# A change to a kernel

A Trainium2 kernel in Tile for eight cores. Each change is traced through the code before it is run; then its result is given, and at the end why.

## The inputs

From the reference program:

~~~python
kernel_name = 'mk_adj_resnorm_d4_adj_r2_f84c0d'
~~~

The reference program's inputs, by name, type and shape, before any split over the cores:

~~~text
x: bfloat16 [4096, 128]
adj: bfloat16 [4096, 4096]
L0_gnn_w_global: bfloat16 [1]
L0_gnn_w_local: bfloat16 [4096]
L0_gnn_W_agg: bfloat16 [128, 128]
L1_gnn_H_v: bfloat16 [128, 1]
L2_gnn_W1: bfloat16 [128, 16]
L2_gnn_W2: bfloat16 [16, 128, 128]
L2_gnn_b: bfloat16 [16, 128]
L3_gnn_W: bfloat16 [128, 128]
L3_gnn_b: bfloat16 [128]
~~~

## The kernel

This version passes the check below.

~~~python
import concourse.bass as bass
from concourse import mybir
from concourse.masks import make_identity
AF = mybir.ActivationFunctionType
OP = mybir.AluOpType
AX = mybir.AxisListType
ET = mybir.EngineType
BF = mybir.dt.bfloat16
F32 = mybir.dt.float32
I32 = mybir.dt.int32
EPS = 1e-5
RING = ("core_a", "core_b", "hbm")
SUM_LO, SUM_HI = 0.007, 8000.0
POOL_MUL = ((0, 1, 2), (0, 1, 2))
DVE_MUL = ((), (3, 4))
SPLIT_Z = (0, 1, 2, 3, 4)
GATHER = "R p q f -> S p R q f"
def input_shard_spec():
    return {"adj": (RING, None), "L0_gnn_w_local": (RING,)}
def kernel(tc, ins, outs):
    nc = tc.nc
    pid = nc.sync.partition_id()
    with tc.sbuf_pool(name="const", bufs=1) as cp, tc.sbuf_pool(name="work", bufs=1) as wk, \
            tc.psum_pool(name="psum", bufs=1) as pp:
        with tc.manual_schedule():
            body(tc, nc, pid, ins, outs, cp, wk, pp)
def body(tc, nc, pid, ins, outs, cp, wk, pp):
    x, adj, out = ins["x"], ins["adj"], outs[0]
    act, dve, pool, pe, sp = nc.scalar, nc.vector, nc.gpsimd, nc.tensor, nc.sync
    A = cp.tile([128, 8, 4, 512], BF, name="A")
    AT = cp.tile([128, 32, 512], BF, name="AT")
    MK = cp.tile([128, 2, 32, 256], BF, name="MK")
    ZE = cp.tile([128, 2, 32, 256], BF, name="ZE")
    xs = cp.tile([128, 16, 2, 128], BF, name="xs")
    xo = cp.tile([128, 4, 128], BF, name="xo")
    sc_all = cp.tile([128, 2, 8, 2], F32, name="sc_all")
    x1_all = cp.tile([128, 2, 8, 2, 129], BF, name="x1_all")
    z_all = cp.tile([128, 2, 8, 2, 129], BF, name="z_all")
    def as_rows(t):
        return t[:].rearrange("p h r q f -> p (h r q f)")[:, 0:4096].rearrange(
            "p (h r q f) -> p h r q f", h=2, r=8, q=2)
    x3_all, o_all = as_rows(x1_all), as_rows(z_all)
    scf32 = ZE[:, 1].rearrange("p t i -> p (t i)").bitcast(F32)
    base = scf32[:, 2048:2560].rearrange("p (b f) -> p b f", b=4)
    sB = scf32[:, 2560:3072]
    wagg = cp.tile([128, 128], BF, name="wagg")
    w1 = cp.tile([128, 16], BF, name="w1")
    w2 = cp.tile([128, 16, 128], BF, name="w2")
    b2 = cp.tile([16, 128], BF, name="b2")
    w3 = cp.tile([128, 128], BF, name="w3")
    hb = cp.tile([128, 128], BF, name="hb")
    b3 = cp.tile([128, 128], BF, name="b3")
    wl = cp.tile([128, 4], BF, name="wl")
    wg = cp.tile([128, 1], BF, name="wg")
    def bank(i, shape, dt, name):
        return pp.tile(shape, dt, name=name, tag=f"b{i}")
    def blocks(h):
        return (2 * h, 2 * h + 1)
    def cols(h):
        return slice(256 * h, 256 * h + 256)
    xr = x.rearrange("(u p q) f -> p u q f", u=16, q=2)
    ar = adj.rearrange("(h p q) j -> p h q j", h=2, q=2)
    def load_a(r, c0=0, c1=512):
        for h in range(2):
            eng = act if h and r == 0 else sp
            eng.dma_start(out=A[:, r, 2 * h:2 * h + 2, c0:c1], in_=ar[:, h, :, 512 * r + c0:512 * r + c1])
    def load_x(u0, u1):
        sp.dma_start(out=xs[:, u0:u1], in_=xr[:, u0:u1])
    load_a(0, 0, 256)
    load_a(0, 256, 512)
    act.preload_act_table_set("natural_log_exp_and_others")
    load_a(1)
    load_x(0, 4)
    sp.dma_start(out=wl[:].rearrange("p (h q) -> p h q", h=2),
                 in_=ins["L0_gnn_w_local"].rearrange("(h p q) -> p h q", h=2, q=2))
    sp.dma_start(out=wg[:], in_=ins["L0_gnn_w_global"][:].partition_broadcast(128))
    load_a(2)
    load_x(4, 8)
    load_a(3)
    load_x(8, 12)
    load_a(4)
    load_x(12, 16)
    load_a(5)
    load_a(6)
    load_a(7)
    sp.dma_start(out=xo[:].rearrange("p (h q) f -> p h q f", h=2),
                 in_=x[bass.ds(pid * 512, 512), :].rearrange("(h p q) f -> p h q f", h=2, q=2))
    sp.dma_start(out=wagg[:], in_=ins["L0_gnn_W_agg"][:, :])
    sp.dma_start(out=hb[:], in_=ins["L1_gnn_H_v"][:, :].rearrange("f o -> (o f)").partition_broadcast(128))
    sp.dma_start(out=w3[:], in_=ins["L3_gnn_W"][:, :])
    sp.dma_start(out=w1[:], in_=ins["L2_gnn_W1"][:, :])
    sp.dma_start(out=b2[:], in_=ins["L2_gnn_b"][:, :])
    sp.dma_start(out=b3[:], in_=ins["L3_gnn_b"][:].partition_broadcast(128))
    sp.dma_start(out=w2[:], in_=ins["L2_gnn_W2"].rearrange("k c f -> c k f"))
    idb = cp.tile([128, 128], BF, name="idb")
    idf = cp.tile([128, 128], F32, name="idf")
    ones = cp.tile([128, 128], F32, name="ones")
    ones_b = cp.tile([128, 1], BF, name="ones_b")
    epst = cp.tile([128, 1], F32, name="epst")
    x1b = wk.tile([128, 4, 129], BF, name="x1b")
    zb = wk.tile([128, 4, 129], BF, name="zb")
    dve.memset(ZE[:, 0, 0:2], 0.0)
    dve.memset(ones[:], 1.0)
    dve.memset(epst[:], EPS)
    make_identity(nc, idb[:])
    make_identity(nc, idf[:])
    pool.memset(ones_b[:], 1.0)
    pool.memset(x1b[:, :, 128:129], 1.0)
    pool.memset(zb[:, :, 128:129], 1.0)
    def keep_clock(n, i, src):
        warm = bank(i, [128, 512], F32, "warm")
        for _ in range(n):
            pe.matmul(warm[:], lhsT=src[:, 0:128], rhs=src, start=True, stop=True)
    keep_clock(5, 1, ZE[:, 0, 0:2, :].rearrange("p t i -> p (t i)"))
    with tc.collective(replica_groups=[list(range(8))], sems=10,
                       shared_outs=[sc_all[:], x1_all[:], z_all[:]]) as cc:
        sems = iter(cc.sems)
        def send(dst, src, pat=GATHER):
            sem = next(sems)
            inc = cc.remote_dma_broadcast_einops(dst, src, remote_sem=sem, repeat=pat)
            return lambda: cc.wait_inc(sem, inc, acquire=[dst])
        def ln_stats(y, bs, name):
            n = len(bs)
            st = wk.tile([128, n, 6], F32, name=name + "st")
            mv = wk.tile([128, n, 2], F32, name=name + "mv")
            rs = wk.tile([128, n], F32, name=name + "rs")
            nm = wk.tile([128, n], F32, name=name + "nm")
            for i, b in enumerate(bs):
                dve.bn_stats(st[:, i], y[:, b])
            for i in range(n):
                dve.bn_aggr(mv[:, i], st[:, i])
            return mv, rs, nm
        def ln_rstd(mv, rs):
            act.activation(rs[:], mv[:, :, 1], AF.Ln, bias=epst[:, 0:1])
            act.activation(rs[:], rs[:], AF.Exp, scale=-0.5)
        def ln_shift(mv, rs, nm):
            dve.scalar_tensor_tensor(nm[:], mv[:, :, 0], -1.0, rs[:], OP.mult, OP.mult)
        def ln_apply(dst, y, bs, rs, nm, engines):
            for i, b in enumerate(bs):
                e = engines[i]
                if e == "a":
                    act.activation(dst(b), y[:, b], AF.Identity, scale=rs[:, i:i + 1], bias=nm[:, i:i + 1])
                else:
                    eng = dve if e == "v" else pool
                    eng.tensor_scalar(dst(b), y[:, b], rs[:, i:i + 1], nm[:, i:i + 1], OP.mult, OP.add)
        sg = wk.tile([128, 5], F32, name="sg")
        s = wk.tile([128, 4], F32, name="s")
        s2 = wk.tile([128, 4], F32, name="s2")
        hc = wk.tile([128, 128], F32, name="hc")
        hm = wk.tile([128, 1], F32, name="hm")
        gb = wk.tile([128, 512], BF, name="gb")
        w3T = wk.tile([128, 128], BF, name="w3T")
        y = wk.tile([128, 4, 128], F32, name="y")
        g_ps = bank(0, [128, 512], F32, "g_ps")
        def slots(u):
            t = 16 * (u % 2) + 2 * (u // 2)
            return slice(t, t + 2)
        def transposes(u):
            p = bank(4 + u % 4, [128, 2, 4, 128], BF, "tp")
            for q in range(2):
                for b in range(4):
                    pe.transpose(p[:, q, b, :], A[:, u // 2, b, 256 * (u % 2) + q:256 * (u % 2) + 256:2], idb[:])
            dst = AT[:, slots(u)].rearrange("p k (b i) -> p k b i", b=4)
            if u < 15:
                act.copy(dst, p[:])
            else:
                act.copy(dst[:, 0], p[:, 0])
                dve.tensor_copy(dst[:, 1], p[:, 1])
        def layer0(u):
            for q in range(2):
                pe.matmul(g_ps[:], lhsT=xs[:, u, q, :], rhs=AT[:, slots(u)][:, q, :],
                          start=(u == 0 and q == 0), stop=(u == 15 and q == 1))
        def mask(u):
            grp = slots(u).start // 4
            for h in range(2):
                mk, at = MK[:, h, slots(u)], AT[:, slots(u), cols(h)]
                if grp in POOL_MUL[h] + DVE_MUL[h]:
                    dve.tensor_scalar(mk, at, 0.0, None, OP.not_equal)
                else:
                    dve.tensor_scalar(mk, at, 0.0, -1.0, OP.is_equal, OP.mult)
        for u in range(16):
            transposes(u)
            if u >= 2:
                layer0(u - 2)
            if 2 <= u <= 14:
                mask(u - 2)
            if u == 5:
                dve.tensor_scalar(sg[:, 0:4], wl[:], -1.0, 87.0, OP.mult, OP.min)
                dve.tensor_scalar(sg[:, 4:5], wg[:], -1.0, 87.0, OP.mult, OP.min)
            if u == 7:
                act.activation(sg[:], sg[:], AF.Exp)
            if u == 8:
                dve.tensor_scalar(sg[:], sg[:], 1.0, None, OP.add)
                dve.reciprocal(sg[:], sg[:])
                dve.tensor_scalar(s[:], sg[:, 0:4], sg[:, 4:5], None, OP.mult)
                dve.tensor_scalar(s2[:], s[:], -1.0, 2.0, OP.mult, OP.add)
            if u == 10:
                ps = bank(1, [128, 512], F32, "ps")
                for b in range(4):
                    pe.transpose(ps[:, 128 * b:128 * b + 128], s[:, b:b + 1].to_broadcast([128, 128]), idf[:])
            if u == 11:
                act.copy(sB, ps[:])
        for b in range(4):
            pool.tensor_scalar(base[:, b], xo[:, b], s2[:, b:b + 1], 0.0, OP.mult, OP.add)
        layer0(14)
        layer0(15)
        x1f = wk.tile([128, 4, 128], F32, name="x1f")
        sco = wk.tile([128, 4], F32, name="sco")
        junk = wk.tile([128, 4, 128], BF, name="junk")
        sraw = wk.tile([128, 4], F32, name="sraw")
        pa = [bank(1 + h, [128, 2, 128], F32, f"pa{h}") for h in range(2)]
        scf = sc_all[:].rearrange("p h r q -> p (h r q)")
        def gate(h):
            dve.tensor_tensor(gb[:, cols(h)], g_ps[:, cols(h)], sB[:, cols(h)], OP.mult)
            for q in range(2):
                b = 2 * h + q
                pe.matmul(pa[h][:, q], lhsT=gb[:, b * 128:(b + 1) * 128], rhs=wagg[:],
                          start=(q == 0), stop=True, skip_group_check=True)
        def stats0(h):
            dve.scalar_tensor_tensor(y[:, 2 * h:2 * h + 2], pa[h][:], 0.0, base[:, 2 * h:2 * h + 2], OP.max, OP.add)
            return ln_stats(y, blocks(h), f"l0{h}")
        def scores(h, mv, rs):
            ln_rstd(mv, rs)
            for b in blocks(h):
                dve.tensor_tensor_reduce(junk[:, b], y[:, b], hc[:], 1.0, 0.0, OP.mult, OP.add, sraw[:, b:b + 1])
            dve.tensor_tensor(sco[:, 2 * h:2 * h + 2], sraw[:, 2 * h:2 * h + 2], rs[:], OP.mult)
            return send(sc_all[:, h], sco[:, 2 * h:2 * h + 2], "R p q -> S p R q")
        def rows1(h, mv, rs, nm, engines):
            ln_shift(mv, rs, nm)
            ln_apply(lambda b: x1b[:, b, 0:128], y, blocks(h), rs, nm, engines)
            return send(x1_all[:, h], x1b[:, 2 * h:2 * h + 2])
        def logits(h, g):
            for t in range(4 * g, 4 * g + 4):
                at = AT[:, t].rearrange("p (h i) -> p h i", h=2)
                if g in SPLIT_Z:
                    dve.tensor_scalar(ZE[:, h, t], at[:, h], scf[:, t:t + 1], 60.0, OP.mult, OP.min)
                elif h == 0:
                    dve.tensor_scalar(ZE[:, :, t], at, scf[:, t:t + 1], 60.0, OP.mult, OP.min)
        def exps(h, g):
            ze = ZE[:, h, 4 * g:4 * g + 4]
            act.activation(ze, ze, AF.Exp)
        def mul_mask(eng, h, g):
            ze = ZE[:, h, 4 * g:4 * g + 4]
            eng.tensor_tensor(ze, ze, MK[:, h, 4 * g:4 * g + 4], OP.mult)
        gate(0)
        gate(1)
        dve.tensor_reduce(hm[:], hb[:], AX.X, OP.add)
        dve.tensor_scalar(hm[:], hm[:], 1.0 / 128, None, OP.mult)
        dve.tensor_scalar(hc[:], hb[:], hm[:, 0:1], None, OP.subtract)
        tw = bank(3, [128, 128], BF, "tw")
        pe.transpose(tw[:], w3[:], idb[:])
        act.copy(w3T[:], tw[:])
        keep_clock(14, 4, AT[:, 0, :])
        ln0 = stats0(0)
        w_sc = [scores(0, *ln0[:2])]
        w_x1 = [rows1(0, *ln0, "va")]
        w_sc[0]()
        ln1 = stats0(1)
        logits(0, 0)
        w_sc.append(scores(1, *ln1[:2]))
        exps(0, 0)
        w_x1.append(rows1(1, *ln1, "vv"))
        w_x1[0]()
        w_sc[1]()
        w_x1[1]()
        for h, ln in enumerate((ln0, ln1)):
            ln_apply(lambda b: x1f[:, b], y, blocks(h), ln[1], ln[2], "pp")
        x2b = wk.tile([128, 4, 128], BF, name="x2b")
        x2f = wk.tile([128, 4, 128], F32, name="x2f")
        x3b = wk.tile([128, 4, 128], BF, name="x3b")
        x3f = x1f
        ob = wk.tile([128, 4, 128], BF, name="ob")
        y2 = wk.tile([128, 4, 128], F32, name="y2")
        y3 = y4 = y2
        rec = wk.tile([128, 4], F32, name="rec")
        nT = wk.tile([16, 512], BF, name="nT")
        x2T = wk.tile([128, 512], BF, name="x2T")
        yb = wk.tile([128, 512], BF, name="yb")
        base3 = wk.tile([128, 4, 128], F32, name="base3")
        rsum = wk.tile([128, 4], F32, name="rsum")
        okq = wk.tile([128, 2, 2], BF, name="okq")
        oki = wk.tile([1, 1], I32, name="oki")
        u_sb = wk.tile([128, 4, 4, 256], BF, name="u_sb")
        node = wk.tile([128, 2, 16], BF, name="node")
        x1v = x1_all[:].rearrange("p h r q f -> p (h r q) f")
        zv = z_all[:].rearrange("p h r q f -> p (h r q) f")
        x3v = x3_all.rearrange("p h r q f -> p (h r q) f")
        num = [bank(h, [128, 2, 256], F32, f"num{h}") for h in range(2)]
        started = set()
        def attend(src, h, gs, stop=False):
            for g in gs:
                for t in range(4 * g, 4 * g + 4):
                    for q in range(2):
                        pe.matmul(num[h][:, q, 0:129], lhsT=src[:, h, t, 128 * q:128 * q + 128], rhs=x1v[:, t, :],
                                  start=(h not in started), stop=(stop and g == gs[-1] and t % 4 == 3), skip_group_check=True)
                        started.add(h)
        def row_sums(h):
            rc, sm = rec[:, 2 * h:2 * h + 2], num[h][:, :, 128]
            dve.tensor_scalar(rc, sm, 1e-30, None, OP.max)
            dve.tensor_scalar(okq[:, h], sm, SUM_LO, None, OP.is_ge)
            dve.reciprocal(rc, rc)
            dve.scalar_tensor_tensor(okq[:, h], sm, SUM_HI, okq[:, h], OP.is_le, OP.mult)
        def count_ok(h):
            for q in range(2):
                pe.matmul(ck[:], lhsT=ones_b[:], rhs=okq[:, h, q:q + 1],
                          start=(h == 0 and q == 0), stop=(h == 1 and q == 1), skip_group_check=True)
        def residual1(h):
            for q in range(2):
                b = 2 * h + q
                dve.scalar_tensor_tensor(y2[:, b], num[h][:, q, 0:128], rec[:, b:b + 1], x1f[:, b], OP.mult, OP.add)
        def x2_t(h):
            tp = bank(3, [128, 256], BF, "tp2")
            for q in range(2):
                pe.transpose(tp[:, q * 128:(q + 1) * 128], x2b[:, 2 * h + q], idb[:])
            dve.tensor_copy(x2T[:, cols(h)], tp[:])
        def nodes(h):
            nd = bank(3, [128, 2, 16], F32, "nd")
            for q in range(2):
                c = 256 * h + 128 * q
                pe.matmul(nd[:, q], lhsT=x2T[:, c:c + 128], rhs=w1[:], start=(q == 0), stop=True, skip_group_check=True)
            dve.tensor_copy(node[:], nd[:])
        spreads = {}
        def spread(h, g):
            nb = spreads[h, g] = bank(4 + g % 3, [128, 4, 256], BF, "nb")
            for i in range(4):
                for q in range(2):
                    pe.transpose(nb[:, i, q * 128:(q + 1) * 128],
                                 node[:, q, 4 * g + i:4 * g + i + 1].to_broadcast([128, 128]), idb[:])
        def scale_x(h, g):
            dve.tensor_tensor(u_sb[:, g], spreads[h, g][:], x2T[:, cols(h)].unsqueeze(1).to_broadcast([128, 4, 256]), OP.mult)
        def contract(h, g, zp):
            for i in range(4):
                for q in range(2):
                    pe.matmul(zp[:, q], lhsT=u_sb[:, g, i, q * 128:(q + 1) * 128], rhs=w2[:, 4 * g + i],
                              start=(g == 0 and i == 0 and q == 0), stop=(g == 3 and i == 3), skip_group_check=True)
        def node_n(h):
            np_ = bank(3, [16, 256], F32, "np")
            pe.matmul(np_[:], lhsT=w1[:], rhs=x2T[:, cols(h)], start=True, stop=True)
            act.copy(nT[:, cols(h)], np_[:])
        mask(14)
        attend(MK, 0, [3])
        for g in range(1, 8):
            logits(0, g)
            exps(0, g)
            if g == 2:
                mask(13)
            if g == 3:
                mask(15)
        for g in POOL_MUL[0]:
            mul_mask(pool, 0, g)
        attend(MK, 0, [4, 5, 6])
        attend(ZE, 0, [0, 3])
        attend(MK, 0, [7])
        attend(ZE, 0, [4, 1, 5, 6, 2, 7], stop=True)
        for g in range(3):
            logits(1, g)
        ck = bank(2, [1, 1], F32, "ck")
        row_sums(0)
        residual1(0)
        ln0 = ln_stats(y2, blocks(0), "l10")
        attend(MK, 1, [5, 6, 7])
        count_ok(0)
        logits(1, 3)
        for g in (0, 1, 5):
            exps(1, g)
        ln_rstd(*ln0[:2])
        ln_shift(*ln0)
        ln_apply(lambda b: x2b[:, b], y2, blocks(0), *ln0[1:], "vv")
        logits(1, 4)
        for g in (3, 4, 2, 6, 7):
            exps(1, g)
        for g in POOL_MUL[1]:
            mul_mask(pool, 1, g)
        ln_apply(lambda b: x2f[:, b], y2, blocks(0), *ln0[1:], "pp")
        attend(ZE, 1, [5])
        x2_t(0)
        attend(ZE, 1, [0])
        nodes(0)
        mul_mask(dve, 1, 3)
        spread(0, 0)
        attend(ZE, 1, [3])
        spread(0, 1)
        mul_mask(dve, 1, 4)
        scale_x(0, 0)
        attend(ZE, 1, [4, 1])
        spread(0, 2)
        scale_x(0, 1)
        scale_x(0, 2)
        attend(ZE, 1, [6, 2, 7], stop=True)
        spread(0, 3)
        zp0 = bank(7, [128, 2, 128], F32, "zp0")
        for g in range(3):
            contract(0, g, zp0)
        row_sums(1)
        residual1(1)
        ln1 = ln_stats(y2, blocks(1), "l11")
        count_ok(1)
        scale_x(0, 3)
        dve.tensor_scalar(oki[:], ck[:], 511.5, None, OP.is_ge)
        contract(0, 3, zp0)
        ln_rstd(*ln1[:2])
        ln_shift(*ln1)
        ln_apply(lambda b: x2b[:, b], y2, blocks(1), *ln1[1:], "va")
        node_n(0)
        dve.tensor_copy(zb[:, 0:2, 0:128], zp0[:])
        ln_apply(lambda b: x2f[:, b], y2, blocks(1), *ln1[1:], "pp")
        ok = nc.values_load(oki[0:1, 0:1], engines=[ET.PE, ET.Activation, ET.DVE, ET.Pool, ET.SP], min_val=0, max_val=1)
        with tc.If(ok < 1):
            with tc.sbuf_pool(name="fb", bufs=1) as fb:
                mrow = fb.tile([128, 4], F32, name="mrow")
                dgt = fb.tile([128, 128], F32, name="dgt")
                rm = fb.tile([128, 4], F32, name="rm")
                ef = fb.tile([128, 4, 128], BF, name="ef")
                eT = fb.tile([128, 4, 128], BF, name="eT")
                xs32 = xs[:].rearrange("p u q f -> p (u q f)").bitcast(F32)
                acc = xs32[:, 0:516].rearrange("p (b f) -> p b f", b=4)
                zf = xs32[:, 516:1028].rearrange("p (b f) -> p b f", b=4)
                pen = xs32[:, 1028:1540].rearrange("p (b f) -> p b f", b=4)
                sP = bank(4, [128, 128], F32, "sP")
                tP = bank(5, [128, 4, 128], BF, "tP")
                oP = [bank(6 + h, [128, 2, 256], F32, f"oP{h}") for h in range(2)]
                A6 = A[:].rearrange("p r b (h c q) -> p r b h c q", h=2, q=2)
                def true_logits(r, b):
                    dve.tensor_scalar(dgt[:], idf[:], sc_all[:, b // 2, bass.ds(r, 1), b % 2], None, OP.mult)
                    pe.matmul(sP[:], lhsT=ones[:], rhs=dgt[:], start=True, stop=True)
                    a = A6[:, bass.ds(r, 1), :, b // 2, :, b % 2].rearrange("p r b c -> p (r b) c")
                    dve.tensor_scalar(pen, a, 0.0, -3e38, OP.is_equal, OP.mult)
                    for i in range(4):
                        dve.tensor_tensor(zf[:, i], a[:, i], sP[:], OP.mult)
                    dve.tensor_tensor(zf, zf, pen, OP.add)
                dve.memset(mrow[:], -1e38)
                dve.memset(acc, 0.0)
                with tc.For_i(0, 8, 1) as r:
                    for b in range(4):
                        true_logits(r, b)
                        dve.tensor_reduce(rm[:], zf, AX.X, OP.max)
                        dve.tensor_tensor(mrow[:], mrow[:], rm[:], OP.max)
                dve.tensor_scalar(mrow[:], mrow[:], -1.0, None, OP.mult)
                with tc.For_i(0, 8, 1) as r:
                    for b in range(4):
                        true_logits(r, b)
                        for i in range(4):
                            act.activation(ef[:, i], zf[:, i], AF.Exp, bias=mrow[:, i:i + 1])
                            pe.transpose(tP[:, i], ef[:, i], idb[:])
                        dve.tensor_copy(eT[:], tP[:])
                        xv = x1_all[:, b // 2, bass.ds(r, 1), b % 2, :].rearrange("p r f -> p (r f)")
                        for i in range(4):
                            pe.matmul(oP[i // 2][:, i % 2, 0:129], lhsT=eT[:, i], rhs=xv,
                                      start=(i % 2 == 0), stop=True, skip_group_check=True)
                        for h in range(2):
                            dve.tensor_tensor(acc[:, 2 * h:2 * h + 2], acc[:, 2 * h:2 * h + 2], oP[h][:, :, 0:129], OP.add)
                dve.tensor_scalar(mrow[:], acc[:, :, 128], 1e-30, None, OP.max)
                dve.reciprocal(mrow[:], mrow[:])
                for i in range(4):
                    dve.scalar_tensor_tensor(y2[:, i], acc[:, i, 0:128], mrow[:, i:i + 1], x1f[:, i], OP.mult, OP.add)
                lnf = ln_stats(y2, (0, 1, 2, 3), "fb")
                ln_rstd(*lnf[:2])
                ln_shift(*lnf)
                ln_apply(lambda b: x2b[:, b], y2, (0, 1, 2, 3), *lnf[1:], "vvvv")
                ln_apply(lambda b: x2f[:, b], y2, (0, 1, 2, 3), *lnf[1:], "vvvv")
                x2_t(0)
                nodes(0)
                zpf = bank(7, [128, 2, 128], F32, "zpf")
                for g in range(4):
                    spread(0, g)
                    scale_x(0, g)
                    contract(0, g, zpf)
                node_n(0)
                dve.tensor_copy(zb[:, 0:2, 0:128], zpf[:])
        w_z = [send(z_all[:, 0], zb[:, 0:2])]
        x2_t(1)
        nodes(1)
        zp1 = bank(2, [128, 2, 128], F32, "zp1")
        acc2 = [bank(h, [128, 2, 256], F32, f"acc{h}") for h in range(2)]
        def node_bias(h):
            for q in range(2):
                b = 2 * h + q
                pe.matmul(acc2[h][:, q, 0:128], lhsT=nT[:, b * 128:(b + 1) * 128], rhs=b2[:],
                          start=(q == 0), stop=False, skip_group_check=True)
        def spmm2(ih, ts):
            for t in ts:
                for q in range(2):
                    b = 2 * ih + q
                    pe.matmul(acc2[ih][:, q, 0:129], lhsT=AT[:, t, b * 128:(b + 1) * 128], rhs=zv[:, t, :],
                              start=False, stop=(t == 31), skip_group_check=True)
        w_z[0]()
        node_bias(0)
        for g in range(3):
            spread(1, g)
            scale_x(1, g)
        spmm2(0, range(0, 2))
        spread(1, 3)
        scale_x(1, 3)
        contract(1, 0, zp1)
        spmm2(0, range(2, 4))
        contract(1, 1, zp1)
        spmm2(0, range(4, 6))
        node_n(1)
        contract(1, 2, zp1)
        spmm2(0, range(6, 8))
        contract(1, 3, zp1)
        dve.tensor_copy(zb[:, 2:4, 0:128], zp1[:])
        w_z.append(send(z_all[:, 1], zb[:, 2:4]))
        w_z[1]()
        node_bias(1)
        spmm2(0, range(8, 16))
        spmm2(1, range(16))
        spmm2(0, range(16, 32))
        spmm2(1, range(16, 32))
        w_x3 = []
        for h in range(2):
            dve.scalar_tensor_tensor(y3[:, 2 * h:2 * h + 2], acc2[h][:, :, 0:128], 0.0,
                                     x2f[:, 2 * h:2 * h + 2], OP.max, OP.add)
            ln = ln_stats(y3, blocks(h), f"l2{h}")
            ln_rstd(*ln[:2])
            ln_shift(*ln)
            ln_apply(lambda b: x3b[:, b], y3, blocks(h), *ln[1:], "va")
            w_x3.append(send(x3_all[:, h], x3b[:, 2 * h:2 * h + 2]))
            dve.tensor_copy(rsum[:, 2 * h:2 * h + 2], acc2[h][:, :, 128])
            ln_apply(lambda b: x3f[:, b], y3, blocks(h), *ln[1:], "pp")
        for w in w_x3:
            w()
        for b in range(4):
            dve.scalar_tensor_tensor(base3[:, b], b3[:], rsum[:, b:b + 1], x3f[:, b], OP.mult, OP.add)
        g3 = [bank(4 + h, [128, 256], F32, f"g3{h}") for h in range(2)]
        def spmm3(ih, ts):
            for t in ts:
                pe.matmul(g3[ih][:], lhsT=x3v[:, t, :], rhs=AT[:, t, cols(ih)], start=(t == 0), stop=(t == 31))
        spmm3(0, range(16))
        spmm3(1, range(16))
        spmm3(0, range(16, 32))
        outr = out.rearrange("(r h p q) f -> h p r q f", r=8, h=2, q=2)
        w_o = []
        for h in range(2):
            dve.tensor_copy(yb[:, cols(h)], g3[h][:])
            if h == 0:
                spmm3(1, range(16, 32))
            p4 = bank(6 + h, [128, 2, 128], F32, f"p4{h}")
            for q in range(2):
                b = 2 * h + q
                pe.matmul(p4[:, q], lhsT=yb[:, b * 128:(b + 1) * 128], rhs=w3T[:],
                          start=(q == 0), stop=True, skip_group_check=True)
            dve.tensor_tensor(y4[:, 2 * h:2 * h + 2], p4[:], base3[:, 2 * h:2 * h + 2], OP.add)
            ln = ln_stats(y4, blocks(h), f"l3{h}")
            ln_rstd(*ln[:2])
            ln_shift(*ln)
            ln_apply(lambda b: ob[:, b], y4, blocks(h), *ln[1:], "va")
            w_o.append(send(o_all[:, h], ob[:, 2 * h:2 * h + 2]))
        for h in range(2):
            w_o[h]()
            sp.dma_start(out=outr[h], in_=o_all[:, h])
~~~

## The check

Each version is built for the chip and then run in the instruction-level simulator with its race detector on. The run must end, and the outputs must be finite and agree with the reference within bounds. A version can fail by a data race, a semaphore race, a deadlock, NaN or inf, wrong values, a read of memory that it has not written, or a refusal by the build. The simulator fills memory that was never written with NaN and refuses most reads of bytes that still belong to an earlier tile. Tile gives a tile its slot at its first write; tiles of one tag take their slots in the order in which the code first writes them, while other ready work may be reordered; a deadlock over slots is found when the kernel is built.

## Change 1, to the kernel above

~~~diff
--- before.py
+++ after.py
@@ -11,8 +11,7 @@
 EPS = 1e-5
 RING = ("core_a", "core_b", "hbm")
 SUM_LO, SUM_HI = 0.007, 8000.0
-POOL_MUL = ((0, 1, 2), (0, 1, 2))
-DVE_MUL = ((), (3, 4))
+POOL_MUL = ((0, 1, 2), (5, 6, 7))
 SPLIT_Z = (0, 1, 2, 3, 4)
 GATHER = "R p q f -> S p R q f"
 def input_shard_spec():
@@ -174,7 +173,7 @@
             grp = slots(u).start // 4
             for h in range(2):
                 mk, at = MK[:, h, slots(u)], AT[:, slots(u), cols(h)]
-                if grp in POOL_MUL[h] + DVE_MUL[h]:
+                if grp in POOL_MUL[h]:
                     dve.tensor_scalar(mk, at, 0.0, None, OP.not_equal)
                 else:
                     dve.tensor_scalar(mk, at, 0.0, -1.0, OP.is_equal, OP.mult)
@@ -239,9 +238,9 @@
         def exps(h, g):
             ze = ZE[:, h, 4 * g:4 * g + 4]
             act.activation(ze, ze, AF.Exp)
-        def mul_mask(eng, h, g):
+        def mul_mask(h, g):
             ze = ZE[:, h, 4 * g:4 * g + 4]
-            eng.tensor_tensor(ze, ze, MK[:, h, 4 * g:4 * g + 4], OP.mult)
+            pool.tensor_tensor(ze, ze, MK[:, h, 4 * g:4 * g + 4], OP.mult)
         gate(0)
         gate(1)
         dve.tensor_reduce(hm[:], hb[:], AX.X, OP.add)
@@ -250,7 +249,7 @@
         tw = bank(3, [128, 128], BF, "tw")
         pe.transpose(tw[:], w3[:], idb[:])
         act.copy(w3T[:], tw[:])
-        keep_clock(14, 4, AT[:, 0, :])
+        keep_clock(21, 4, AT[:, 0, :])
         ln0 = stats0(0)
         w_sc = [scores(0, *ln0[:2])]
         w_x1 = [rows1(0, *ln0, "va")]
@@ -259,7 +258,9 @@
         logits(0, 0)
         w_sc.append(scores(1, *ln1[:2]))
         exps(0, 0)
-        w_x1.append(rows1(1, *ln1, "vv"))
+        w_x1.append(rows1(1, *ln1, "pp"))
+        logits(0, 1)
+        exps(0, 1)
         w_x1[0]()
         w_sc[1]()
         w_x1[1]()
@@ -321,7 +322,7 @@
             dve.tensor_copy(node[:], nd[:])
         spreads = {}
         def spread(h, g):
-            nb = spreads[h, g] = bank(4 + g % 3, [128, 4, 256], BF, "nb")
+            nb = spreads[h, g] = bank(4 + (g if h else g % 3), [128, 4, 256], BF, "nb")
             for i in range(4):
                 for q in range(2):
                     pe.transpose(nb[:, i, q * 128:(q + 1) * 128],
@@ -337,72 +338,78 @@
             np_ = bank(3, [16, 256], F32, "np")
             pe.matmul(np_[:], lhsT=w1[:], rhs=x2T[:, cols(h)], start=True, stop=True)
             act.copy(nT[:, cols(h)], np_[:])
+        logits(0, 2)
         mask(14)
-        attend(MK, 0, [3])
-        for g in range(1, 8):
-            logits(0, g)
+        mask(13)
+        for g in range(2, 8):
+            if g > 2:
+                logits(0, g)
             exps(0, g)
-            if g == 2:
-                mask(13)
-            if g == 3:
+            if g == 4:
                 mask(15)
         for g in POOL_MUL[0]:
-            mul_mask(pool, 0, g)
-        attend(MK, 0, [4, 5, 6])
-        attend(ZE, 0, [0, 3])
+            mul_mask(0, g)
+        attend(MK, 0, [3])
+        attend(ZE, 0, [0])
+        attend(MK, 0, [4, 5])
+        attend(ZE, 0, [3, 4, 1])
+        attend(MK, 0, [6])
+        attend(ZE, 0, [5])
         attend(MK, 0, [7])
-        attend(ZE, 0, [4, 1, 5, 6, 2, 7], stop=True)
-        for g in range(3):
-            logits(1, g)
+        attend(ZE, 0, [6, 2, 7], stop=True)
+        for g in (5, 6, 7):
+            exps(1, g)
+        logits(1, 0)
         ck = bank(2, [1, 1], F32, "ck")
         row_sums(0)
         residual1(0)
         ln0 = ln_stats(y2, blocks(0), "l10")
-        attend(MK, 1, [5, 6, 7])
+        attend(MK, 1, [0, 1, 2])
         count_ok(0)
-        logits(1, 3)
-        for g in (0, 1, 5):
-            exps(1, g)
+        logits(1, 1)
         ln_rstd(*ln0[:2])
         ln_shift(*ln0)
         ln_apply(lambda b: x2b[:, b], y2, blocks(0), *ln0[1:], "vv")
+        for g in range(5):
+            exps(1, g)
+        mul_mask(1, 5)
+        mul_mask(1, 6)
+        ln_apply(lambda b: x2f[:, b], y2, blocks(0), *ln0[1:], "pp")
+        mul_mask(1, 7)
+        logits(1, 2)
+        attend(MK, 1, [3])
+        x2_t(0)
+        attend(MK, 1, [4])
+        nodes(0)
+        logits(1, 3)
+        attend(ZE, 1, [5])
+        spread(0, 0)
         logits(1, 4)
-        for g in (3, 4, 2, 6, 7):
-            exps(1, g)
-        for g in POOL_MUL[1]:
-            mul_mask(pool, 1, g)
-        ln_apply(lambda b: x2f[:, b], y2, blocks(0), *ln0[1:], "pp")
-        attend(ZE, 1, [5])
-        x2_t(0)
         attend(ZE, 1, [0])
-        nodes(0)
-        mul_mask(dve, 1, 3)
-        spread(0, 0)
-        attend(ZE, 1, [3])
         spread(0, 1)
-        mul_mask(dve, 1, 4)
         scale_x(0, 0)
-        attend(ZE, 1, [4, 1])
+        attend(ZE, 1, [1])
         spread(0, 2)
         scale_x(0, 1)
+        attend(ZE, 1, [6, 2])
         scale_x(0, 2)
-        attend(ZE, 1, [6, 2, 7], stop=True)
         spread(0, 3)
-        zp0 = bank(7, [128, 2, 128], F32, "zp0")
-        for g in range(3):
-            contract(0, g, zp0)
+        attend(ZE, 1, [3, 7, 4], stop=True)
         row_sums(1)
         residual1(1)
         ln1 = ln_stats(y2, blocks(1), "l11")
         count_ok(1)
+        zp0 = bank(7, [128, 2, 128], F32, "zp0")
+        for g in range(3):
+            contract(0, g, zp0)
+        dve.tensor_scalar(oki[:], ck[:], 511.5, None, OP.is_ge)
         scale_x(0, 3)
-        dve.tensor_scalar(oki[:], ck[:], 511.5, None, OP.is_ge)
         contract(0, 3, zp0)
+        keep_clock(6, 2, AT[:, 0, :])
         ln_rstd(*ln1[:2])
         ln_shift(*ln1)
         ln_apply(lambda b: x2b[:, b], y2, blocks(1), *ln1[1:], "va")
-        node_n(0)
-        dve.tensor_copy(zb[:, 0:2, 0:128], zp0[:])
+        act.copy(zb[:, 0:2, 0:128], zp0[:])
         ln_apply(lambda b: x2f[:, b], y2, blocks(1), *ln1[1:], "pp")
         ok = nc.values_load(oki[0:1, 0:1], engines=[ET.PE, ET.Activation, ET.DVE, ET.Pool, ET.SP], min_val=0, max_val=1)
         with tc.If(ok < 1):
@@ -465,7 +472,6 @@
                     spread(0, g)
                     scale_x(0, g)
                     contract(0, g, zpf)
-                node_n(0)
                 dve.tensor_copy(zb[:, 0:2, 0:128], zpf[:])
         w_z = [send(z_all[:, 0], zb[:, 0:2])]
         x2_t(1)
@@ -483,30 +489,29 @@
                     b = 2 * ih + q
                     pe.matmul(acc2[ih][:, q, 0:129], lhsT=AT[:, t, b * 128:(b + 1) * 128], rhs=zv[:, t, :],
                               start=False, stop=(t == 31), skip_group_check=True)
+        for g in range(4):
+            spread(1, g)
+            scale_x(1, g)
+        node_n(0)
+        node_n(1)
         w_z[0]()
         node_bias(0)
-        for g in range(3):
-            spread(1, g)
-            scale_x(1, g)
-        spmm2(0, range(0, 2))
-        spread(1, 3)
-        scale_x(1, 3)
+        node_bias(1)
         contract(1, 0, zp1)
+        contract(1, 1, zp1)
+        spmm2(0, range(2))
+        contract(1, 2, zp1)
         spmm2(0, range(2, 4))
-        contract(1, 1, zp1)
-        spmm2(0, range(4, 6))
-        node_n(1)
-        contract(1, 2, zp1)
-        spmm2(0, range(6, 8))
         contract(1, 3, zp1)
-        dve.tensor_copy(zb[:, 2:4, 0:128], zp1[:])
+        dve.tensor_copy(zb[:, 2, 0:128], zp1[:, 0])
+        act.copy(zb[:, 3, 0:128], zp1[:, 1])
         w_z.append(send(z_all[:, 1], zb[:, 2:4]))
         w_z[1]()
-        node_bias(1)
-        spmm2(0, range(8, 16))
+        spmm2(0, range(4, 16))
         spmm2(1, range(16))
         spmm2(0, range(16, 32))
         spmm2(1, range(16, 32))
+        keep_clock(9, 2, AT[:, 0, :])
         w_x3 = []
         for h in range(2):
             dve.scalar_tensor_tensor(y3[:, 2 * h:2 * h + 2], acc2[h][:, :, 0:128], 0.0,
@@ -516,7 +521,7 @@
             ln_shift(*ln)
             ln_apply(lambda b: x3b[:, b], y3, blocks(h), *ln[1:], "va")
             w_x3.append(send(x3_all[:, h], x3b[:, 2 * h:2 * h + 2]))
-            dve.tensor_copy(rsum[:, 2 * h:2 * h + 2], acc2[h][:, :, 128])
+            act.copy(rsum[:, 2 * h:2 * h + 2], acc2[h][:, :, 128])
             ln_apply(lambda b: x3f[:, b], y3, blocks(h), *ln[1:], "pp")
         for w in w_x3:
             w()
@@ -526,26 +531,36 @@
         def spmm3(ih, ts):
             for t in ts:
                 pe.matmul(g3[ih][:], lhsT=x3v[:, t, :], rhs=AT[:, t, cols(ih)], start=(t == 0), stop=(t == 31))
-        spmm3(0, range(16))
-        spmm3(1, range(16))
-        spmm3(0, range(16, 32))
         outr = out.rearrange("(r h p q) f -> h p r q f", r=8, h=2, q=2)
-        w_o = []
-        for h in range(2):
-            dve.tensor_copy(yb[:, cols(h)], g3[h][:])
-            if h == 0:
-                spmm3(1, range(16, 32))
-            p4 = bank(6 + h, [128, 2, 128], F32, f"p4{h}")
+        w_o, p4s = [], {}
+        def to_sbuf(h):
+            c = 256 * h
+            act.copy(yb[:, c:c + 128], g3[h][:, 0:128])
+            dve.tensor_copy(yb[:, c + 128:c + 256], g3[h][:, 128:256])
+        def times_w(h):
+            p4 = p4s[h] = bank(6 + h, [128, 2, 128], F32, f"p4{h}")
             for q in range(2):
                 b = 2 * h + q
                 pe.matmul(p4[:, q], lhsT=yb[:, b * 128:(b + 1) * 128], rhs=w3T[:],
                           start=(q == 0), stop=True, skip_group_check=True)
-            dve.tensor_tensor(y4[:, 2 * h:2 * h + 2], p4[:], base3[:, 2 * h:2 * h + 2], OP.add)
+        def last(h):
+            dve.tensor_tensor(y4[:, 2 * h:2 * h + 2], p4s[h][:], base3[:, 2 * h:2 * h + 2], OP.add)
             ln = ln_stats(y4, blocks(h), f"l3{h}")
             ln_rstd(*ln[:2])
             ln_shift(*ln)
             ln_apply(lambda b: ob[:, b], y4, blocks(h), *ln[1:], "va")
             w_o.append(send(o_all[:, h], ob[:, 2 * h:2 * h + 2]))
+        spmm3(0, range(16))
+        spmm3(1, range(4))
+        spmm3(0, range(16, 32))
+        to_sbuf(0)
+        spmm3(1, range(4, 9))
+        times_w(0)
+        spmm3(1, range(9, 32))
+        last(0)
+        to_sbuf(1)
+        times_w(1)
+        last(1)
         for h in range(2):
             w_o[h]()
             sp.dma_start(out=outr[h], in_=o_all[:, h])
~~~

### Trace

1. Hunks in order.
- Constants: `POOL_MUL[1]` becomes (5, 6, 7) and `DVE_MUL` goes, so the form of `MK[:, 1]` changes per group.
- `mask`, `mul_mask`: these follow the new constants, and multiplication is now on `pool` only.
- `keep_clock(21, 4, ...)`: more matmuls into tag b4.
- `rows1(1, ..., "pp")`: `x1b` blocks 2 and 3 are written by `pool`. `logits(0, 1)` and `exps(0, 1)` move before the x1 waits.
- `spread`: for h=1 the banks are 4, 5, 6, 7.
- Attention section: masks, logits, exps, attends and mul_masks are reordered. `keep_clock(6, 2, ...)` enters b2. `zb[:, 0:2]` is copied by `act`.
- Fallback: `node_n(0)` is removed there and reappears after the `If`.
- Layer 2: spreads, `node_n`, `node_bias`, contracts and `spmm2` are reordered. The `zb` copy is split, and `keep_clock(9, 2, ...)` is added.
- `rsum` is copied by `act`.
- Last layer: split into `to_sbuf`, `times_w` and `last`.

2. Mask forms. Is each group of h=1 treated consistently? For g in 5, 6, 7, `OP.not_equal` gives a 0/1 mask, and `mul_mask(1, 5)`, `(1, 6)`, `(1, 7)` use it. For g = 0..4 the mask is -1 at zeros, used by `attend(MK, 1, [0, 1, 2])`, `[3]` and `[4]`. The ZE attends are 5, 0, 1, 6, 2, then 3, 7, 4, so all eight appear once and `stop` falls on group 4. For h=0 the MK attends are 3, 4, 5, 6, 7, and the ZE attends are 0, 3, 4, 1, 5, 6, 2, 7. Both sets are complete.

3. Mask timing. `mask(14)` covers slots 14:16 (group 3), `mask(13)` 28:30 and `mask(15)` 30:32 (group 7). The in-loop masks are u = 0..12. All are emitted before the MK attend that reads them.

4. Early logits. `logits(0, 1)` reads `scf[:, 4]` to `scf[:, 7]`, columns of `sc_all[:, 0]`. `w_sc[0]()` acquires that part and stands earlier. `logits(0, 2)` comes later still. For g = 5, 6, 7, `logits(0, g)` writes both halves of ZE, since those groups are outside `SPLIT_Z`. So `exps(1, 5)`, `exps(1, 6)` and `exps(1, 7)` have written inputs. Group 5 overlays `sB` (f32 2560:3072 is t 20:24), whose readers, the two `gate` calls, are already emitted.

5. Does each `exps(1, g)` for g = 0..4 follow its `logits(1, g)`? The new emission order reads:
- `logits(1, 0)` after the `(5, 6, 7)` exps;
- `logits(1, 1)` after `count_ok(0)`;
- `for g in range(5): exps(1, g)` after the "vv" `ln_apply`;
- `logits(1, 2)` after `mul_mask(1, 7)`;
- `logits(1, 3)` after `nodes(0)`;
- `logits(1, 4)` after `spread(0, 0)`.

Trips g=0 and g=1 are in order. Trip g=2 runs `act.activation(ze, ze, AF.Exp)` on `ZE[:, 1, 8:12]` when no `logits(1, 2)` has been emitted.

6. Could something else have written `ZE[:, 1, 8:12]`? In f32 words of `ZE[:, 1]`, t 8:12 is 1024:1536.
- `base` holds 2048:2560 (t 16:20) and `sB` holds 2560:3072 (t 20:24).
- The memset is on `ZE[:, 0, 0:2]`.
- `logits(0, 2)` has g in `SPLIT_Z`, so it writes only `ZE[:, 0, t]`.

Nothing writes t 8:12 of half 1 before the exp. Trip g=3, `ZE[:, 1, 12:16]`, f32 1536:2048, is equally unwritten. Trip g=4 reads the stale f32 bytes of `base` as bf16.

7. Might scheduling put the logits first? Dependencies follow the traced code: `logits(1, 2)` writes bytes that the earlier-emitted `exps(1, 2)` reads and writes, so it must wait for the exp. Reordering of ready work cannot invert that pair. The read of unwritten bytes therefore happens on every schedule.

8. What would follow if the read were tolerated? NaN goes into `ZE[:, 1, 8:16]`, then `logits(1, 2)` and `logits(1, 3)` overwrite it with raw logits, without exp. `attend(ZE, 1, [2])` would sum those with the -1 mask, so the sums lose meaning. `okq` may drop below the 511.5 count and the fallback would then recompute from `sc_all` and `x1_all`. The final output could thus be finite, even correct. The unwritten read itself remains.

9. Bank 2. `ck` is last read by the `oki` instruction, emitted before `keep_clock(6, 2, ...)`. `zp1` is first written after that, and `keep_clock(9, 2, ...)` follows the copies of `zp1`. The order of first writes is consistent.

10. Bank 7. `zp0` is read by `act.copy(zb[:, 0:2, 0:128], zp0[:])`, then the fallback uses `oP` and `zpf`, then `spread(1, 3)`, then `p4` for h=1. Each successor is first written after the earlier tile's last reader is emitted. Bank 4 no longer carries both g=0 and g=3 for h=1.

11. Does `node_n(0)` after the `If` see the right `x2T`? `x2_t(0)` writes columns 0:256 in the normal path and again in the fallback; `x2_t(1)` writes 256:512. `nT` is written by both `node_n` calls before `node_bias(0)` and `node_bias(1)`. `acc2[1]` takes b1 after the readers of `num[1]`.

12. `spmm2(0, ...)` covers 0:2, 2:4, 4:16 and 16:32, and the first sixteen rows need only `w_z[0]`. The second half follows `w_z[1]()`. In the last layer `spmm3(1, ...)` covers 0:4, 4:9 and 9:32, and `to_sbuf(1)` follows. The new copies out of PSUM are on `act` and `dve`, which the Trainium skill's PSUM page lists as readers; `pool` touches only SBUF.

13. Weighing: the rest of the reorder holds together. The one certain fault is `exps(1, 2)` and `exps(1, 3)` reading parts of `ZE[:, 1]` that no instruction has written, met before any output is formed. A NaN complaint over the same read is the near alternative, and wrong values come later. The forecast is a failure by a read of memory never written.

Verdict before the run: it reads memory that it has not written, or goes out of bounds (chance of passing: 4 in 100).

### Result

The version read memory that it had not written, or went out of bounds.

~~~text
concourse.bass_interp.WorkerFailure: Worker process crashed during simulation: 1 (exit code 1), 2 (exit code 1), 3 (exit code 1), 4 (exit code 1), 5 (exit code 1), 7 (exit code 1), 8 (exit code 1)
Worker 1 raised RuntimeError: Attempt to read data for sbuf tensor ZE_110 (id: 9) accessed memory that's uninitialized
(The other workers' errors are in this exception's `raised`, and on stderr.)
~~~

## Trying a fix

Steps 5 and 6 already found this fault. The message's `ZE_110` is the tile `ZE`, uninitialized when Worker 1 read it; it gives no offset, so `exps(1, 2)` is only the likely first reader. Each exp of groups 2, 3 and 4 must follow its own `logits(1, g)`.

~~~diff
--- before.py
+++ after.py
@@ -371,5 +371,5 @@
         ln_shift(*ln0)
         ln_apply(lambda b: x2b[:, b], y2, blocks(0), *ln0[1:], "vv")
-        for g in range(5):
+        for g in range(2):
             exps(1, g)
         mul_mask(1, 5)
@@ -378,4 +378,5 @@
         mul_mask(1, 7)
         logits(1, 2)
+        exps(1, 2)
         attend(MK, 1, [3])
         x2_t(0)
@@ -383,7 +384,9 @@
         nodes(0)
         logits(1, 3)
+        exps(1, 3)
         attend(ZE, 1, [5])
         spread(0, 0)
         logits(1, 4)
+        exps(1, 4)
         attend(ZE, 1, [0])
         spread(0, 1)
~~~

Groups 0 and 1 keep their place after `logits(1, 1)`, and groups 2, 3 and 4 are each exponentiated right after their logits and before their ZE attends. All eight groups of h=1 then get one exp. No tile, bank or semaphore is added. The remaining risk is a second fault that the early crash hid in the reordered banks, the later `node_n` calls or the last layer; a recount of those finds none, so a pass is likely. Chance of passing: 90 in 100.

The patched version passed the check.

The run confirms that one exp per group, each behind the `logits` call that writes its slice, ends the read of unwritten bytes and that the outputs agree with the reference; the patched version was not run on a chip. It cures the fault. It gives up only the single batch of five exps: the three moved ones now stand among the later `logits`, and the rest of the reorder stays. Emitting `logits(1, 2)` to `logits(1, 4)` before the batch of five would restore the same order; that was not run.

## Why change 1 failed

The deciding rule is the check's: memory that was never written must as a rule not be read, and an in-place exp reads its slice before it writes it. Before the change, `exps(1, 0)`, `(1, 1)` and `(1, 5)` stood after `logits(1, 3)`, and the other five exps of half 1 after `logits(1, 4)`, so every slice had its logits first.

What a chip does at the read was not run. If it does not stop there, `logits` would overwrite the exp's result, so raw logits in groups 2 to 4 would enter `attend(ZE, 1, ...)`. The half-1 numerators and sums are then wrong; whether `okq` always diverts to the fallback is not settled, so harm to the output is possible rather than certain.

The trace in hindsight. Steps 5 to 7 decided it, and they hold: the emission order, the unwritten t 8:12, and the dependence that keeps `logits(1, 2)` behind the exp.

Step 8 is incomplete on groups: it says "`ZE[:, 1, 8:16]`", while group 4 (t 16:20), which step 6 had noted, also ends as raw logits. That slice held old bytes of `base`, so a repair that moved only `exps(1, 2)` and `exps(1, 3)` would have ended the unwritten read and left group 4 wrong. Step 13 leaves it out again: it calls `exps(1, 2)` and `exps(1, 3)` "the one certain fault", but `exps(1, 4)` ahead of `logits(1, 4)` is the same misordering and just as certain, though its bytes had been written.

The result settles the read itself. The bank handovers, the moved `node_n(0)` and the `spmm` ranges of steps 9 to 12 remain in the patched version, which passes the check.

To carry over. When a loop of in-place operations is regrouped among their producers, list for every trip the producer of that slice and confirm it is emitted earlier, counting which halves a shared producer really writes.
